# A change to a kernel

A Trainium2 kernel in raw Bass. Each change is traced through the code before it is run; then its result is given, and at the end why.

## The inputs

From the reference program:

~~~python
kernel_name = 'mk_flamingo_gated_d1_seqx_r4_29f8eb'
~~~

The reference program's inputs, by name, type and shape:

~~~text
x: float32 [4, 512, 256]
ctx_1024: float32 [4, 512, 256]
g_xattn: float32 [1]
g_ffn: float32 [1]
L0_xattn_Wq: float32 [256, 256]
L0_xattn_bq: float32 [256]
L0_xattn_Wk: float32 [256, 256]
L0_xattn_bk: float32 [256]
L0_xattn_Wv: float32 [256, 256]
L0_xattn_bv: float32 [256]
L0_xattn_Wo: float32 [256, 256]
L0_xattn_bo: float32 [256]
L0_ffn_router_w: float32 [8, 256]
L0_ffn_router_b: float32 [8]
L0_ffn_expert_w: float32 [8, 256, 256]
L0_ffn_expert_b: float32 [8, 256]
~~~

## The kernel

This version passes the check below. Parts that the changes do not touch are left out, as marked.

~~~python
from contextlib import ExitStack
import numpy as np
import concourse.bass as bass
from concourse import mybir
P = 128
B, L, D = 4, 512, 256
H, DK = 16, 16
E = 8
S = L // P
C = D // P
G = 4
J = 64
HC = P // DK
ROWS = B * H
PAIR = 2 * H
TILES = 2 * S
BLOCKS = TILES + E - 1
PAIRS = (BLOCKS + 1) // 2
RING = 3
TOPK = 6
EPS = 1e-5
F32 = mybir.dt.float32
# ... lines 23 to 25 left out
ALU = mybir.AluOpType
ACT = mybir.ActivationFunctionType
AX_X = mybir.AxisListType.X
SMALL = dict(hones=HC, crow=P, idn=P, order=E, parts=2, rb=E, gates=2, bias=D, rw=C * E, eb=D)
TABLES = dict(before=P, ones=P, step=E, lower=E * E, number=BLOCKS)
PER_ROUND = dict(
    stats_ok=S, aggr_ok=S, var_ok=1, ln_ok=1, rs_ok=1, newton_ok=4, xn_ok=S, half_ok=1, xc_ok=3,
    chalf_ok=1, cc_ok=3, xspec_done=C, cspec_done=C, xhi_ok=C, xlo_ok=C, chi_ok=C, clo_ok=C,
    q_done=C, k_done=C, k_ok=C, m_ok=3 * C, prod0_ok=2, prod_ok=1, sum_done=1, v_done=C, v_ok=C,
    wspec_done=C, n_ok=3 * C, vp0_ok=2, vp_ok=1, y_done=2, y_ok=2, even_done=1, odd_done=1, res1_ok=2, res2_ok=2,
    stats2_ok=S, aggr2_ok=S, var2_ok=1, ln2_ok=1, rs2_ok=1, newton2_ok=4, xn2_ok=S,
    turned_done=C, t_ok=C, logit_done=1, ebias_done=S, bias_ok=S,
# ... lines 38 to 41 left out
    cspec_ok=1, corr_done=1, corr_ok=1, top_ok=1, topi_ok=1, lasti_ok=1, wmax_ok=1, exp_ok=1, keep1_ok=1, keep2_ok=1,
    keep3_ok=1, wsum_ok=1, wr_ok=1, w_ok=1, wt_done=1, wt_ok=1, whalf_ok=1, wc_ok=3, wf_done=1, wfhi_ok=1, wflo_ok=1)
ONCE = """table_in small_in wqk_in wvo_in inv_in cnt_in pick_in ew_in gate_ok cleared tables_in scattered0 scattered1 out_done tables_ok whi_ok wlo_ok pick_ok
    ewhi_ok ewlo_ok ebhi_ok eblo_ok ebpart_ok eb_ok zero_ok""".split()
def after(name, r, k=None):
    n = PER_ROUND[name]
    return r * n + (n if k is None else k)
# ... lines 49 to 52 left out
    def angle(times, freqs):
        return 2 * np.pi * ((times[:, None] * freqs[None, :]) % L) / L
# ... lines 55 to 77 left out
def build(nc, x, ctx, wqk, wvo, ew, fwd_table, inv_table, small_in, counts, head_pick, sort_tables, out):
    es = ExitStack()
    with es:
        def sb(name, shape, dt=F32):
            return es.enter_context(nc.sbuf_tensor(name, shape, dt))
        bank = [es.enter_context(nc.psum_tensor(f"bank{n}", [P, 512], F32)) for n in range(8)]
        x_spec_ps = bank[0:2]
        c_spec_ps = [bank[2:4], bank[6:8], bank[0:2], bank[0:2]]
        q_ps = bank[2:4]
        k_ps = v_ps = bank[4:6]
        corr_spec_ps = bank[6]
        corr_ps = bank[7]
        wt_ps = bank[7]
        wf_ps = bank[7]
        wspec_ps = bank[0:2]
        y_ps = [bank[2:4], bank[4:6]] * 2
        even_ps = [bank[2], bank[4]] * 2
        odd_ps = [bank[3], bank[5]] * 2
        turned_ps = bank[6]
        logit_ps = bank[7][:, 0:TILES * E]
        rank_ps = bank[7][:, P:P + (TILES + 1) * E]
        mt_ps = bank[0][:, 0:2 * P]
        ebias_ps = bank[0:2]
        block_ps = [bank[n] for n in (2, 3, 6)]
        expert_ps = [bank[n] for n in (4, 5, 7)]
        fwd = sb("fwd", [P, 6 * P])
        inv = sb("inv", [P, G, L])
# ... lines 105 to 195 left out
        gathered = [[es.enter_context(nc.semaphore(f"gathered{r}_{t}")) for t in range(TILES)] for r in range(2)]
        sorted_x = [nc.dram_tensor(f"sorted_x{r}", (BLOCKS * P, D), F32, kind="Internal").ap() for r in range(2)]
        sorted_y = [nc.dram_tensor(f"sorted_y{r}", (BLOCKS * P, D), F32, kind="Internal").ap() for r in range(2)]
        s = {n: es.enter_context(nc.semaphore(n)) for n in (*PER_ROUND, *ONCE)}
        x_in = [es.enter_context(nc.semaphore(f"x_in{b}")) for b in range(B)]
        c_in = [es.enter_context(nc.semaphore(f"c_in{b}")) for b in range(B)]
        block = es.enter_context(nc.Block())
        def wait(eng, name, r, k=None):
            if after(name, r, k) > 0:
                eng.wait_ge(s[name], after(name, r, k))
        def f32(t):
            return t.bitcast(F32)
        @block.sync
        def _(sp):
            def load_x(b):
                sp.dma_start(x_sb[:, b], x[b].rearrange("(s p) d -> p s d", p=P)).then_inc(x_in[b], 16)
            def load_context(b):
                wait(sp, "cc_ok", b - 2)
                sp.dma_start(ctx_sb[:, b % 2], ctx[b].rearrange("(s p) d -> p s d", p=P)).then_inc(c_in[b], 16)
# ... lines 215 to 253 left out
            def context(b):
                p = b % 2
                pool.wait_ge(c_in[b], 16)
                wait(pool, "cspec_done", b - 2)
                pool.tensor_tensor(cc[:, p, 2:4], ctx_sb[:, p, 0:2], ctx_sb[:, p, 2:4], ALU.subtract).then_inc(s["cc_ok"], 1)
                pool.tensor_tensor(chalf[:, :, :], ctx_sb[:, p, 0:2], ctx_sb[:, p, 2:4], ALU.add).then_inc(s["chalf_ok"], 1)
                wait(pool, "chalf_ok", b)
                pool.tensor_tensor(cc[:, p, 0], chalf[:, 0], chalf[:, 1], ALU.add).then_inc(s["cc_ok"], 1)
                pool.tensor_tensor(cc[:, p, 1], chalf[:, 0], chalf[:, 1], ALU.subtract).then_inc(s["cc_ok"], 1)
                wait(pool, "cc_ok", b)
            def weights_low(n):
                pool.wait_ge(s["whi_ok"], n + 1)
                pool.tensor_tensor(w_lo[:, n], w_raw[:, n], f32(w_hi[:, n]), ALU.subtract).then_inc(s["wlo_ok"], 1)
            def spectra(m):
                return m.rearrange("p c g r j -> p (c g) r j")
            def real(b, a, done, op):
                a, o = spectra(a[:, :, :, :, :]), spectra(prod[:, b % 2])
                pool.tensor_tensor(o[:, :, 0], a[:, :, 0], a[:, :, 1], op).then_inc(s[done], 1)
            def ends(b, done):
                pool.tensor_copy(prod[:, b % 2, :, 0, :, 0], m1[:, :, 0, :, 0]).then_inc(s[done], 1)
            def correlate(b):
                wait(pool, "sum_done", b - 2)
                wait(pool, "m_ok", b)
                real(b, m1, "prod0_ok", ALU.add)
                m, o = spectra(m2[:, :, :, :, :]), spectra(prod[:, b % 2])
                pool.tensor_tensor(o[:, :, 1], m[:, :, 1], m[:, :, 0], ALU.subtract).then_inc(s["prod0_ok"], 1)
                wait(pool, "prod0_ok", b)
                ends(b, "prod_ok")
            def convolve(b):
                wait(pool, "sum_done", B - 1) if b < 2 else wait(pool, "y_done", b - 2)
                wait(pool, "n_ok", b)
                real(b, m1, "vp0_ok", ALU.subtract)
                wait(pool, "vp0_ok", b)
                ends(b, "vp_ok")
            def scatter(r):
                pool.wait_ge(s["cleared"], 32)
                wait(pool, "index_ok", r)
                for t in range(TILES):
                    wait(pool, "xn2_ok", 2 * r + t // S)
                    pool.indirect_dma_start(sorted_x[r], bass.IndirectOffsetOnAxis(index[:, r, t:t + 1], 0),
                                            xn2[2 * r + t // S][:, t % S], None).then_inc(s[f"scattered{r}"], 16)
            def gather(r):
                for k in range(4):
                    wait(pool, f"stored{k}", r)
                for t in range(TILES):
                    pool.indirect_dma_start(yg[r][t], None, sorted_y[r],
                                            bass.IndirectOffsetOnAxis(index[:, r, t:t + 1], 0)).then_inc(gathered[r][t], 16)
# ... lines 301 to 322 left out
            def log_root(b, var_ok, ln_ok, rs_ok):
                wait(act, var_ok, b)
                act.activation(root[:, b % 2, 1], root[:, b % 2, 0], ACT.Ln).then_inc(s[ln_ok], 1)
                wait(act, ln_ok, b)
                act.activation(root[:, b % 2, 2], root[:, b % 2, 1], ACT.Exp, scale=-0.5).then_inc(s[rs_ok], 1)
            def normalise(p, dst, src, done, tiles=range(S)):
                for t in tiles:
                    act.activation(dst(t), src(t), ACT.Identity, bias=root[:, p, 4, t:t + 1], scale=root[:, p, 3, t:t + 1]).then_inc(s[done], 1)
            def normalise_x(b):
                wait(act, "newton_ok", b)
                wait(act, "xc_ok", b - 1)
                normalise(b % 2, lambda t: xn[:, t], lambda t: x_sb[:, b, t], "xn_ok", range(2 if b < 2 else S))
            def normalise_tokens(b):
                wait(act, "newton2_ok", b)
                normalise(b % 2, lambda t: xn2[b][:, t], lambda t: x_sb[:, b, t], "xn2_ok")
            def split_weight(n):
                act.copy(w_hi[:, n], w_raw[:, n]).then_inc(s["whi_ok"], 1)
            def split_experts(ks):
                for k in ks:
                    act.copy(ew_hi[:, k], ew_raw[:, k]).then_inc(s["ewhi_ok"], 1)
            def x_spectrum(b):
                wait(act, "q_done", b - 2)
                for c in range(C):
                    wait(act, "xspec_done", b, c + 1)
                    act.copy(x_hi[:, b % 2, c], x_spec_ps[c][:, :]).then_inc(s["xhi_ok"], 1)
            def c_spectrum(b):
                for c in range(C):
                    wait(act, "cspec_done", b, c + 1)
                    act.copy(c_hi[:, b, c], c_spec_ps[b][c][:, :]).then_inc(s["chi_ok"], 1)
            def k_out(b):
                wait(act, "m_ok", b - 1)
                for c in range(C):
                    wait(act, "k_done", b, c + 1)
                    act.copy(k_sb[:, c], k_ps[c][:, :]).then_inc(s["k_ok"], 1)
            def v_out(b):
                for c in range(C):
                    wait(act, "v_done", b, c + 1)
                    act.copy(v_sb[:, b, c], v_ps[c][:, :]).then_inc(s["v_ok"], 1)
            def exponentials(r):
                wait(act, "top_ok", r)
                act.mul(last[:, 1:2], top[:, 0:1], -1.0 / DK).then_inc(s["wmax_ok"], 1)
                wait(act, "wmax_ok", r)
                act.activation(ex, corr, ACT.Exp, bias=last[:, 1:2], scale=1.0 / DK).then_inc(s["exp_ok"], 1)
            def weights_out(r):
                wait(act, "wf_done", r)
                wait(act, "wspec_done", 2 * r - 1)
                act.copy(wf_hi[:, :], wf_ps[0:PAIR, :]).then_inc(s["wfhi_ok"], 1)
            def y_out(b):
                wait(act, "odd_done", b - 2)
                wait(act, "cc_ok", B - 1)
                for h in range(2):
                    wait(act, "y_done", b, h + 1)
                    act.copy(y_sb[:, b % 2, 2 * h:2 * h + 2], y_ps[b][h][:, :].rearrange("p (g d) -> p g d", g=2)).then_inc(s["y_ok"], 1)
            def tokens_out(b):
                wait(act, "m_ok", B - 1)
                wait(act, "w_ok", 1)
                wait(act, "logit_done", b - 2)
                for c in range(C):
                    wait(act, "turned_done", b, c + 1)
                    act.copy(t_sb[b % 2][:, c], turned_ps[:, :]).then_inc(s["t_ok"], 1)
            def tables_out():
                act.wait_ge(s["tables_in"], 16)
                act.copy(counters, tables[:, 0:2 * P].rearrange("p (k m) -> p k m", k=2)).then_inc(s["tables_ok"], 1)
            def router(b):
                wait(act, "shift_ok", b)
                act.activation(lg[:, 2], lg[:, 1], ACT.Exp).then_inc(s["prob_ok"], 1)
            def masks_out(r):
                wait(act, "mt_done", r)
                wait(act, "ebias_done", 2 * r - 1)
                act.copy(mt[:, :, :], mt_ps.rearrange("p (b t) -> p b t", b=2)).then_inc(s["mt_ok"], 1)
            def blocks_out(r, k):
                wait(act, "block_turned", r, k + 1)
                wait(act, "block_done", r, k - 3) if k >= 4 else wait(act, "block_done", r - 1, PAIRS - 3 + k)
                n = min(2, BLOCKS - 2 * k) * D
                act.copy(b_hi[:, k % 4, 0:n], block_ps[k % RING][:, 0:n]).then_inc(s["bhi_ok"], 1)
            def products_out(r, k):
                wait(act, "block_done", r, k + 1)
                wait(act, f"stored{k % 4}", r, 16) if k >= 4 else wait(act, f"stored{k}", r - 1)
                n = min(2, BLOCKS - 2 * k)
                act.copy(ys[:, k % 4, 0:n * D], expert_ps[k % RING][:, 0:n * D]).then_inc(s["y_out_ok"], 1)
                wait(act, "y_out_ok", r, k + 1)
                act.dma_start(sorted_y[r][2 * k * P:(2 * k + n) * P].rearrange("(n p) d -> p n d", p=P),
                              ys[:, k % 4, 0:n * D].rearrange("p (n d) -> p n d", n=n)).then_inc(s[f"stored{k % 4}"], 16)
# ... lines 406 to 479 left out
        def _(dve):
            def variances(src, b, stats_ok, aggr_ok, var_ok):
                for t in range(S):
                    dve.bn_stats(stats[:, t], src(t)).then_inc(s[stats_ok], 1)
                wait(dve, stats_ok, b)
                for t in range(S):
                    dve.bn_aggr(mv[:, b % 2, t], stats[:, t]).then_inc(s[aggr_ok], 1)
                wait(dve, aggr_ok, b)
                dve.tensor_scalar(root[:, b % 2, 0], mv[:, b % 2, :, 1], EPS, None, ALU.add).then_inc(s[var_ok], 1)
            def roots(b, rs_ok, newton_ok):
                wait(dve, rs_ok, b)
                steps = root[:, b % 2]
                dve.scalar_tensor_tensor(steps[:, 1], steps[:, 2], -0.5, steps[:, 2], ALU.mult, ALU.mult).then_inc(s[newton_ok], 1)
                wait(dve, newton_ok, b, 1)
                dve.tensor_tensor(steps[:, 1], steps[:, 1], steps[:, 0], ALU.mult).then_inc(s[newton_ok], 1)
                wait(dve, newton_ok, b, 2)
                dve.scalar_tensor_tensor(steps[:, 3], steps[:, 1], 1.5, steps[:, 2], ALU.add, ALU.mult).then_inc(s[newton_ok], 1)
                wait(dve, newton_ok, b, 3)
                dve.scalar_tensor_tensor(steps[:, 4], mv[:, b % 2, :, 0], -1.0, steps[:, 3], ALU.mult, ALU.mult).then_inc(s[newton_ok], 1)
            def x_statistics(b):
                dve.wait_ge(x_in[b], 16)
                wait(dve, "xn_ok", b - 2)
                variances(lambda t: x_sb[:, b, t], b, "stats_ok", "aggr_ok", "var_ok")
            def x_roots(b):
                roots(b, "rs_ok", "newton_ok")
                if b < 2:
                    wait(dve, "newton_ok", b)
                    for t in range(2, S):
                        dve.tensor_scalar(xn[:, t], x_sb[:, b, t], mv[:, b, t, 0:1], root[:, b, 3, t:t + 1],
                                          ALU.subtract, ALU.mult).then_inc(s["xn_ok"], 1)
            def x_combinations(b):
                p = b % 2
                wait(dve, "xspec_done", b - 2)
                wait(dve, "xn_ok", b)
                dve.tensor_tensor(half[:, :, :], xn[:, 0:2], xn[:, 2:4], ALU.add).then_inc(s["half_ok"], 1)
                dve.tensor_tensor(xc[:, p, 2:4], xn[:, 0:2], xn[:, 2:4], ALU.subtract).then_inc(s["xc_ok"], 1)
                wait(dve, "half_ok", b)
                dve.tensor_tensor(xc[:, p, 0], half[:, 0], half[:, 1], ALU.add).then_inc(s["xc_ok"], 1)
                dve.tensor_tensor(xc[:, p, 1], half[:, 0], half[:, 1], ALU.subtract).then_inc(s["xc_ok"], 1)
                wait(dve, "xc_ok", b)
            def x_low(b):
                for c in range(C):
                    wait(dve, "xhi_ok", b, c + 1)
                    dve.tensor_tensor(x_lo[:, b % 2, c], x_spec_ps[c][:, :], f32(x_hi[:, b % 2, c]), ALU.subtract).then_inc(s["xlo_ok"], 1)
            def c_low(b):
                for c in range(C):
                    wait(dve, "chi_ok", b, c + 1)
                    dve.tensor_tensor(c_lo[:, b, c], c_spec_ps[b][c][:, :], f32(c_hi[:, b, c]), ALU.subtract).then_inc(s["clo_ok"], 1)
            def products(c, a_ps, k, done):
                a = a_ps[:, :].rearrange("p (g r j) -> p g r j", g=G, r=2)
                k = k.rearrange("p (g r j) -> p g r j", g=G, r=2)
                dve.tensor_tensor(m1[:, c], a, k, ALU.mult).then_inc(s[done], 1)
                dve.tensor_tensor(m2[:, c, :, 0], a[:, :, 0], k[:, :, 1], ALU.mult).then_inc(s[done], 1)
                dve.tensor_tensor(m2[:, c, :, 1], a[:, :, 1], k[:, :, 0], ALU.mult).then_inc(s[done], 1)
            def correlate(b):
                wait(dve, "prod_ok", b - 1)
                for c in range(C):
                    wait(dve, "k_ok", b, c + 1)
                    wait(dve, "q_done", b, c + 1)
                    products(c, q_ps[c], k_sb[:, c], "m_ok")
# ... lines 540 to 553 left out
            def split_experts(ks):
                for k in ks:
                    dve.wait_ge(s["ewhi_ok"], k + 1)
                    dve.tensor_tensor(ew_lo[:, k], ew_raw[:, k], f32(ew_hi[:, k]), ALU.subtract).then_inc(s["ewlo_ok"], 1)
            def correlation_spectra(r):
                wait(dve, "sum_done", 2 * r + 1)
                wait(dve, "w_ok", r - 1)
                dve.tensor_copy(corr_spec, corr_spec_ps[:, 0:G * ROWS].rearrange("p (g r) -> p g r", g=G)
                                [:, :, r * PAIR:(r + 1) * PAIR]).then_inc(s["cspec_ok"], 1)
            def rank(r):
# ... lines 564 to 587 left out
            def weight_combinations(r):
                wait(dve, "wt_done", r)
                dve.tensor_copy(wt, wt_ps[:, 0:S * PAIR].rearrange("p (s r) -> p s r", s=S)).then_inc(s["wt_ok"], 1)
                wait(dve, "wt_ok", r)
                dve.tensor_tensor(whalf, wt[:, 0:2], wt[:, 2:4], ALU.add).then_inc(s["whalf_ok"], 1)
                dve.tensor_tensor(wc[:, 2:4], wt[:, 0:2], wt[:, 2:4], ALU.subtract).then_inc(s["wc_ok"], 1)
                wait(dve, "whalf_ok", r)
                dve.tensor_tensor(wc[:, 0], whalf[:, 0], whalf[:, 1], ALU.add).then_inc(s["wc_ok"], 1)
                dve.tensor_tensor(wc[:, 1], whalf[:, 0], whalf[:, 1], ALU.subtract).then_inc(s["wc_ok"], 1)
                wait(dve, "wc_ok", r)
            def weights_low(r):
                wait(dve, "wfhi_ok", r)
                wait(dve, "wspec_done", 2 * r - 1)
                dve.tensor_tensor(wf_lo[:, :], wf_ps[0:PAIR, :], f32(wf_hi[:, :]), ALU.subtract).then_inc(s["wflo_ok"], 1)
            def split_biases():
                dve.wait_ge(s["ebhi_ok"], 1)
                dve.tensor_tensor(eb_lo, eb_raw, f32(eb_sb[:, :]), ALU.subtract).then_inc(s["eblo_ok"], 1)
                dve.wait_ge(s["eblo_ok"], 1)
                dve.tensor_scalar(eb_lo, eb_lo, parts[:, 1:2], None, ALU.mult).then_inc(s["ebpart_ok"], 1)
                dve.wait_ge(s["ebpart_ok"], 1)
                dve.scalar_tensor_tensor(eb_sb[:, :], f32(eb_sb[:, :]), parts[:, 0:1], eb_lo, ALU.mult, ALU.add).then_inc(s["eb_ok"], 1)
            def residual(b):
                wait(dve, "even_done", b)
                dve.wait_ge(s["gate_ok"], 2)
                for n in range(2):
                    dve.scalar_tensor_tensor(x_sb[:, b, 2 * n:2 * n + 2], even_ps[b][:, :].rearrange("p (s d) -> p s d", s=2), tg[:, 0:1],
                                             x_sb[:, b, 2 * n:2 * n + 2], ALU.mult, ALU.add).then_inc(s["res1_ok"], 1)
                wait(dve, "res1_ok", b)
                wait(dve, "odd_done", b)
                for n, k in ((0, 0), (1, 2)):
                    dve.scalar_tensor_tensor(x_sb[:, b, 2 * n:2 * n + 2], odd_ps[b][:, :].rearrange("p (s d) -> p s d", s=2), tg[:, k:k + 1],
                                             x_sb[:, b, 2 * n:2 * n + 2], ALU.mult, ALU.add).then_inc(s["res2_ok"], 1)
            def token_variances(b):
                wait(dve, "res2_ok", b)
                wait(dve, "xn_ok", B - 1)
                wait(dve, "xn2_ok", b - 2)
                variances(lambda t: x_sb[:, b, t], b, "stats2_ok", "aggr2_ok", "var2_ok")
            def router(r):
                def wide(t):
                    return t.unsqueeze(2).to_broadcast([P, TILES, E])
# ... lines 628 to 631 left out
                dve.tensor_reduce(col[:, 0], lg[:, 0], AX_X, ALU.max).then_inc(s["lmax_ok"], 1)
                wait(dve, "lmax_ok", r)
                dve.tensor_tensor(lg[:, 1], lg[:, 0], wide(col[:, 0]), ALU.subtract).then_inc(s["shift_ok"], 1)
                wait(dve, "shift_ok", r)
                dve.scalar_tensor_tensor(lg[:, 3], lg[:, 1], 0.0, order.unsqueeze(1).to_broadcast([P, TILES, E]),
                                         ALU.is_equal, ALU.mult).then_inc(s["first_ok"], 1)
                wait(dve, "first_ok", r)
                dve.tensor_reduce(col[:, 3], lg[:, 3], AX_X, ALU.max).then_inc(s["big_ok"], 1)
                wait(dve, "big_ok", r)
                dve.wait_ge(s["tables_ok"], 1)
                wait(dve, "rank_done", r - 1)
                dve.tensor_tensor(chosen.rearrange("p (t e) -> p t e", e=E), lg[:, 3], wide(col[:, 3]), ALU.is_equal).then_inc(s["mask_ok"], 1)
                dve.wait_ge(s["zero_ok"], 2)
                for k in range(2):
                    dve.tensor_tensor(mask.rearrange("p b s e -> p (b s) e")[:, r * TILES:(r + 1) * TILES, k * E:(k + 1) * E],
                                      lg[:, 3], wide(col[:, 3]), ALU.is_equal).then_inc(s["mask_ok"], 1)
            def probabilities(r):
                wait(dve, "prob_ok", r)
                dve.tensor_reduce(col[:, 1], lg[:, 2], AX_X, ALU.add).then_inc(s["psum_ok"], 1)
                wait(dve, "psum_ok", r)
                dve.reciprocal(col[:, 2], col[:, 1]).then_inc(s["rden_ok"], 1)
                wait(dve, "rden_ok", r)
                dve.tensor_scalar(cw[:, 2 * r:2 * r + 2].rearrange("p b s -> p (b s)"), col[:, 2], tg[:, 1:2], None, ALU.mult).then_inc(s["cw_ok"], 1)
            def slots(r):
                def square(t, axis):
                    return t.unsqueeze(axis).to_broadcast([P, E, E])
                n = rank_sb[:, TILES * E:]
                cells = grid[:, 0:E * E].rearrange("p (a e) -> p a e", a=E)
                owners = grid.rearrange("p (n e) -> p n e", n=BLOCKS)
                taken = mask.rearrange("p b s e -> p (b s) e")[:, r * TILES:(r + 1) * TILES, 0:E]
                wait(dve, "mask_ok", r)
                wait(dve, "rank_done", r)
                dve.tensor_copy(rank_sb, rank_ps).then_inc(s["slot_ok"], 1)
                wait(dve, "slot_ok", r, 1)
                dve.tensor_tensor(cells, square(n, 2), square(table["step"], 1), ALU.is_gt).then_inc(s["slot_ok"], 1)
                wait(dve, "slot_ok", r, 2)
                dve.tensor_reduce(nblocks[:, 0], cells, AX_X, ALU.add).then_inc(s["slot_ok"], 1)
                wait(dve, "slot_ok", r, 3)
                dve.tensor_tensor(cells, square(nblocks[:, 0], 1), table["lower"].rearrange("p (a e) -> p a e", a=E), ALU.mult).then_inc(s["slot_ok"], 1)
                wait(dve, "slot_ok", r, 4)
                dve.tensor_reduce(nblocks[:, 1], cells, AX_X, ALU.add).then_inc(s["slot_ok"], 1)
                wait(dve, "slot_ok", r, 5)
                dve.scalar_tensor_tensor(cells, square(nblocks[:, 1], 1), float(P), rank_sb[:, 0:TILES * E].rearrange("p (t e) -> p t e", t=TILES),
                                         ALU.mult, ALU.add).then_inc(s["slot_ok"], 1)
                dve.tensor_tensor(nblocks[:, 2], nblocks[:, 1], nblocks[:, 0], ALU.add).then_inc(s["slot_ok"], 1)
                wait(dve, "slot_ok", r, 7)
                dve.tensor_tensor(cells, cells, taken, ALU.mult).then_inc(s["slot_ok"], 1)
                wait(dve, "slot_ok", r, 8)
                dve.tensor_reduce(slot[:, :], cells, AX_X, ALU.add).then_inc(s["slot_ok"], 1)
                wait(dve, "slot_ok", r, 9)
                dve.tensor_copy(index[:, r], slot[:, :]).then_inc(s["index_ok"], 1)
                dve.tensor_tensor(owners, nblocks[:, 2].unsqueeze(1).to_broadcast([P, BLOCKS, E]),
                                  table["number"].unsqueeze(2).to_broadcast([P, BLOCKS, E]), ALU.is_le).then_inc(s["slot_ok"], 1)
                wait(dve, "slot_ok", r, 10)
                dve.tensor_reduce(whose[:, :], owners, AX_X, ALU.add).then_inc(s["owner_ok"], 1)
                wait(dve, "owner_ok", r)
                dve.tensor_scalar(whose_int[:, r, 0:BLOCKS], whose[:, :], float(E - 1), None, ALU.min).then_inc(s["expert_ok"], 1)
            def biases(b):
                wait(dve, "cw_ok", b // 2)
                for t in range(S):
                    wait(dve, "ebias_done", b, t // 2 * 2 + 2)
                    dve.scalar_tensor_tensor(x_sb[:, b, t], ebias_ps[t // 2][:, t % 2 * D:t % 2 * D + D], cw[:, b, t:t + 1],
                                             x_sb[:, b, t], ALU.mult, ALU.add).then_inc(s["bias_ok"], 1)
            def blocks_low(r, k):
                wait(dve, "bhi_ok", r, k + 1)
                n = min(2, BLOCKS - 2 * k) * D
                dve.tensor_tensor(b_lo[:, k % 4, 0:n], block_ps[k % RING][:, 0:n], f32(b_hi[:, k % 4, 0:n]), ALU.subtract).then_inc(s["blo_ok"], 1)
            def add_products(r):
                for t in range(TILES):
                    b = 2 * r + t // S
                    wait(dve, "bias_ok", b, t % S + 1)
                    dve.wait_ge(gathered[r][t], 16)
                    dve.scalar_tensor_tensor(x_sb[:, b, t % S], yg[r][t], cw[:, b, t % S:t % S + 1], x_sb[:, b, t % S],
                                             ALU.mult, ALU.add).then_inc(s["sum_ok"], 1)
            x_statistics(0)
            x_roots(0)
            x_combinations(0)
            x_statistics(1)
            x_roots(1)
            x_statistics(2)
            x_combinations(1)
            x_low(0)
            x_roots(2)
            c_low(0)
            x_low(1)
            x_combinations(2)
            c_low(1)
            x_statistics(3)
            correlate(0)
            x_roots(3)
            split_experts(range(0, 2))
            x_low(2)
            x_combinations(3)
            c_low(2)
            split_experts(range(2, 4))
            correlate(1)
            split_experts(range(4, C * E // 2))
            x_low(3)
            c_low(3)
            correlation_spectra(0)
            rank(0)
            correlate(2)
            weight_combinations(0)
            split_biases()
            correlate(3)
            weights_low(0)
            convolve(0)
            correlation_spectra(1)
            convolve(1)
            rank(1)
            weight_combinations(1)
            residual(0)
            weights_low(1)
            token_variances(0)
            roots(0, "rs2_ok", "newton2_ok")
            convolve(2)
            residual(1)
            token_variances(1)
            convolve(3)
            roots(1, "rs2_ok", "newton2_ok")
            residual(2)
            token_variances(2)
            roots(2, "rs2_ok", "newton2_ok")
            router(0)
            residual(3)
            token_variances(3)
            slots(0)
            roots(3, "rs2_ok", "newton2_ok")
            probabilities(0)
            biases(0)
            router(1)
            biases(1)
            slots(1)
            probabilities(1)
            for k in range(PAIRS):
                blocks_low(0, k)
                if k == 3:
                    biases(2)
                if k == 6:
                    biases(3)
            for k in range(PAIRS):
                blocks_low(1, k)
            add_products(0)
            add_products(1)
        @block.tensor
        def _(pe):
            matmul = nc.tensor.matmul
            def keep_clock(ps, n):
                for _ in range(n):
                    matmul(ps[:, 0:P], zero[:, :], zero[:, :], start=True, stop=True)
            def transform(ps, rows, part, done):
                matmul(ps[0:rows, 2 * P:], part(2), fwd[:, 2 * P:4 * P], start=True, stop=False)
                matmul(ps[0:rows, 2 * P:], part(3), fwd[:, 4 * P:6 * P], start=False, stop=True)
                matmul(ps[0:rows, 0:P], part(0), fwd[:, 0:P], start=True, stop=True)
                matmul(ps[0:rows, P:2 * P], part(1), fwd[:, P:2 * P], start=True, stop=True).then_inc(s[done], 1)
            def project(ps, n, m, hi, lo, hi_ok, lo_ok, b, done):
                cols = slice(m * P, (m + 1) * P)
                for c in range(C):
                    wait(pe, hi_ok, b, c + 1)
                    matmul(ps[:, :], w_hi[:, n, c, cols], hi[:, c], start=(c == 0), stop=False)
                for c in range(C):
                    matmul(ps[:, :], w_lo[:, n, c, cols], hi[:, c], start=False, stop=False)
                for c in range(C):
                    wait(pe, lo_ok, b, c + 1)
                    matmul(ps[:, :], w_hi[:, n, c, cols], lo[:, c], start=False, stop=False)
                row = slice(32 * n, 32 * n + 1)
                matmul(ps[:, 0:2], bias[row, cols], crow[row, 0:2], start=False, stop=True).then_inc(s[done], 1)
            def x_spectrum(b):
                wait(pe, "xc_ok", b)
                for c in range(C):
                    wait(pe, "xlo_ok", b - 1, c + 1) if b < 3 else wait(pe, "clo_ok", b - 1, c + 1)
                    transform(x_spec_ps[c], P, lambda k: xc[:, b % 2, k, c * P:(c + 1) * P], "xspec_done")
            def c_spectrum(b):
                wait(pe, "cc_ok", b)
                for c in range(C):
                    if b >= 2:
                        wait(pe, "xlo_ok", b, c + 1)
                    transform(c_spec_ps[b][c], P, lambda k: cc[:, b % 2, k, c * P:(c + 1) * P], "cspec_done")
            def k_spectrum(b):
                for m in range(C):
                    if b >= 1:
                        wait(pe, "k_ok", b - 1, m + 1)
                    if b >= 2:
                        wait(pe, "v_ok", b - 2, m + 1)
                    project(k_ps[m], 1, m, c_hi[:, b], c_lo[:, b], "chi_ok", "clo_ok", b, "k_done")
            def q_spectrum(b):
                for m in range(C):
                    wait(pe, "clo_ok", 0, m + 1) if b == 0 else wait(pe, "m_ok", b - 1, 3 * m + 3)
                    project(q_ps[m], 0, m, x_hi[:, b % 2], x_lo[:, b % 2], "xhi_ok", "xlo_ok", b, "q_done")
            def v_spectrum(b):
                for m in range(C):
                    wait(pe, "k_ok", (1, 2, 3, 3)[b], m + 1)
                    wait(pe, "v_ok", b - 1, m + 1)
                    project(v_ps[m], 2, m, c_hi[:, b], c_lo[:, b], "chi_ok", "clo_ok", b, "v_done")
            def head_sums(b):
                wait(pe, "prod_ok", b)
                wait(pe, "clo_ok", 1)
                if b == 2:
                    wait(pe, "cspec_ok", 0)
                for c in range(C):
                    for g in range(G):
                        col = g * ROWS + b * H + c * HC
                        mm = matmul(corr_spec_ps[:, col:col + HC], prod[:, b % 2, c, g].rearrange("p r j -> p (r j)"), hones,
                                    start=True, stop=True)
                mm.then_inc(s["sum_done"], 1)
            def correlations(r):
                pe.wait_ge(s["inv_in"], 16)
                wait(pe, "cspec_ok", r)
                wait(pe, "wflo_ok", r - 1)
                for g in range(G):
                    mm = matmul(corr_ps[0:PAIR, :], corr_spec[:, g], inv[:, g], start=(g == 0), stop=(g == G - 1))
                mm.then_inc(s["corr_done"], 1)
            def turn_weights(r):
                wait(pe, "w_ok", r)
                for q in range(S):
                    mm = nc.tensor.transpose(wt_ps[:, q * PAIR:(q + 1) * PAIR], w_sb[:, q * P:(q + 1) * P], idn[0:PAIR, 0:PAIR])
                mm.then_inc(s["wt_done"], 1)
            def weight_spectrum(r):
                wait(pe, "wc_ok", r)
                transform(wf_ps, PAIR, lambda k: wc[:, k], "wf_done")
            def spread_weights(b):
                pe.wait_ge(s["pick_ok"], 1)
                wait(pe, "wflo_ok", b // 2)
                for c in range(C):
                    wait(pe, "n_ok", b - 1, 3 * c + 3)
                    matmul(wspec_ps[c][:, :], pick[:, b % 2, c], wf_hi[:, :], start=True, stop=False)
                    matmul(wspec_ps[c][:, :], pick[:, b % 2, c], wf_lo[:, :], start=False, stop=True).then_inc(s["wspec_done"], 1)
            def output_spectrum(b):
                wait(pe, "vp_ok", b)
                for h in range(2):
                    if b == 1:
                        wait(pe, "v_ok", B - 1, h + 1)
                    elif b >= 2:
                        wait(pe, ("res1_ok", "res2_ok")[h], b - 2)
                    for g in (2 * h, 2 * h + 1):
                        ps = y_ps[b][h][:, g % 2 * D:g % 2 * D + D]
                        for c in range(C):
                            mm = matmul(ps, prod[:, b % 2, c, g].rearrange("p r j -> p (r j)"), w_raw[:, 3, c],
                                        start=(c == 0), stop=(g > 0 and c == C - 1))
                        if g == 0:
                            mm = matmul(ps, crow[96:97, :], bias[96:97, :], start=False, stop=True)
                    mm.then_inc(s["y_done"], 1)
            def back_to_time(b):
                for h, (ps, done) in enumerate(((even_ps[b], "even_done"), (odd_ps[b], "odd_done"))):
                    wait(pe, "y_ok", b, h + 1)
                    for n in range(2):
                        for g in (2 * h, 2 * h + 1):
                            mm = matmul(ps[:, n * D:(n + 1) * D], inv[:, g, n * P:(n + 1) * P], y_sb[:, b % 2, g],
                                        start=(g == 2 * h), stop=(g == 2 * h + 1))
                    mm.then_inc(s[done], 1)
            def turn_tokens(b, c):
                wait(pe, "xn2_ok", b)
                wait(pe, "t_ok", b, c) if c else wait(pe, "t_ok", b - 1)
                for t in range(S):
                    mm = nc.tensor.transpose(turned_ps[:, t * P:(t + 1) * P], xn2[b][:, t, c * P:(c + 1) * P], idn)
                mm.then_inc(s["turned_done"], 1)
            def logits(b):
                wait(pe, "wflo_ok", 1)
                if b == 2:
                    wait(pe, "lg_ok", 0)
                    wait(pe, "slot_ok", 0, 1)
                wait(pe, "t_ok", b)
                for t in range(S):
                    col = (b % 2 * S + t) * E
                    for c in range(C):
                        mm = matmul(logit_ps[:, col:col + E], t_sb[b % 2][:, c, t * P:(t + 1) * P], rw_raw[:, c], start=(c == 0), stop=(c == C - 1))
                mm.then_inc(s["logit_done"], 1)
            def ranks(r):
                ps = rank_ps.rearrange("p (t e) -> p t e", e=E)
                marks = chosen.rearrange("p (t e) -> p t e", e=E)
                wait(pe, "mask_ok", r, 1)
                matmul(rank_ps, zero[:, :], tables[:, 0:(TILES + 1) * E], start=True, stop=False)
                matmul(ps[:, 0:TILES], counters[:, 0], marks, start=False, stop=False)
                for t in range(TILES):
                    mm = matmul(ps[:, t + 1:], counters[:, 1], marks[:, t].unsqueeze(1).to_broadcast([P, TILES - t, E]),
                                start=False, stop=(t == TILES - 1))
                mm.then_inc(s["rank_done"], 1)
            def turn_masks(r):
                wait(pe, "n_ok", B - 1)
                wait(pe, "bias_ok", 2 * r - 1)
                wait(pe, "mask_ok", r)
                for n in range(2):
                    mm = nc.tensor.transpose(mt_ps[:, n * P:(n + 1) * P], mask[:, 2 * r + n].rearrange("p s e -> p (s e)"), idn)
                mm.then_inc(s["mt_done"], 1)
            def expert_biases(b):
                wait(pe, "bias_ok", b - 1)
                wait(pe, "mt_ok", b // 2)
                pe.wait_ge(s["eb_ok"], 1)
                for t in range(S):
                    rows = slice(32 * t, 32 * t + 32)
                    if t % 2:
                        wait(pe, "ebias_done", b, t)
                    matmul(ebias_ps[t // 2][:, t % 2 * D:t % 2 * D + D], mt[rows, b % 2], eb_sb[rows, :], start=True, stop=True).then_inc(s["ebias_done"], 1)
            def experts_of_blocks(r):
                wait(pe, "expert_ok", r)
                _, whose = nc.values_load_multi_w_load_instructions(whose_int[0:1, r, 0:BLOCKS], engines=[pe.engine], min_val=0, max_val=E - 1,
                                                                    skip_runtime_bounds_check_because="a minimum bounds it")
                return whose
            def turn_blocks(r, k):
                if k >= RING:
                    wait(pe, "blo_ok", r, k - RING + 1)
                else:
                    wait(pe, "res2_ok", 2)
                    wait(pe, "t_ok", B - 1)
                    wait(pe, "blo_ok", r - 1)
                for n in range(2 * k, min(2 * k + 2, BLOCKS)):
                    wait(pe, f"xs_in{n // 4 % 2}", r, 16 * (n // 8 + 1))
                    for c in range(C):
                        mm = nc.tensor.transpose(block_ps[k % RING][:, (n % 2 * C + c) * P:(n % 2 * C + c + 1) * P],
                                                 xs[:, n % 8, c * P:(c + 1) * P], idn)
                mm.then_inc(s["block_turned"], 1)
            def experts(r, k, whose):
                wait(pe, "bhi_ok", r, k + 1)
                wait(pe, "blo_ok", r, k + 1)
                wait(pe, "y_out_ok", r, k - 2) if k >= RING else wait(pe, "y_out_ok", r - 1)
                if r == 0 and k < RING:
                    wait(pe, "res2_ok", 3)
                    wait(pe, "slot_ok", 1, 1)
                for n in range(2 * k, min(2 * k + 2, BLOCKS)):
                    def part(t, c):
                        return t[:, k % 4, (n % 2 * C + c) * P:(n % 2 * C + c + 1) * P]
                    def weight(w, c):
                        w = w[:, :, :].rearrange("p k (e d) -> p (k e) d", d=D)
                        return w[:, bass.ds(whose[n] + c * E, 1)].rearrange("p a d -> p (a d)")
                    terms = [(part(a, c), weight(w, c)) for c in range(C) for a, w in ((b_hi, ew_hi), (b_hi, ew_lo), (b_lo, ew_hi))]
                    for i, (a, w) in enumerate(terms):
                        mm = matmul(expert_ps[k % RING][:, n % 2 * D:n % 2 * D + D], a, w, start=(i == 0), stop=(i == len(terms) - 1))
                mm.then_inc(s["block_done"], 1)
            pe.wait_ge(s["zero_ok"], 1)
            keep_clock(bank[7], 24)
            pe.wait_ge(s["table_in"], 16)
            x_spectrum(0)
            c_spectrum(0)
            keep_clock(bank[7], 10)
            x_spectrum(1)
            pe.wait_ge(s["small_in"], 16)
            pe.wait_ge(s["wlo_ok"], 2)
            k_spectrum(0)
            c_spectrum(1)
            q_spectrum(0)
            x_spectrum(2)
            k_spectrum(1)
            c_spectrum(2)
            q_spectrum(1)
            x_spectrum(3)
            head_sums(0)
            pe.wait_ge(s["ewlo_ok"], C * E // 2)
            pe.wait_ge(s["wlo_ok"], 3)
            v_spectrum(0)
            c_spectrum(3)
            head_sums(1)
            k_spectrum(2)
            correlations(0)
            q_spectrum(2)
            v_spectrum(1)
            turn_weights(0)
            k_spectrum(3)
            q_spectrum(3)
            weight_spectrum(0)
            head_sums(2)
            spread_weights(0)
            v_spectrum(2)
            head_sums(3)
            spread_weights(1)
            correlations(1)
            v_spectrum(3)
            output_spectrum(0)
            turn_weights(1)
            back_to_time(0)
            weight_spectrum(1)
            output_spectrum(1)
            spread_weights(2)
            back_to_time(1)
            turn_tokens(0, 0)
            turn_tokens(0, 1)
            spread_weights(3)
            output_spectrum(2)
            logits(0)
            back_to_time(2)
            output_spectrum(3)
            turn_tokens(1, 0)
            back_to_time(3)
            turn_tokens(1, 1)
            logits(1)
            turn_tokens(2, 0)
            ranks(0)
            turn_tokens(2, 1)
            turn_masks(0)
            expert_biases(0)
            logits(2)
            turn_tokens(3, 0)
            turn_tokens(3, 1)
            logits(3)
            expert_biases(1)
            whose = [experts_of_blocks(0)]
            ranks(1)
            turn_masks(1)
            for r in range(2):
                turn_blocks(r, 0)
                turn_blocks(r, 1)
                for k in range(PAIRS):
                    if k + 2 < PAIRS:
                        turn_blocks(r, k + 2)
                    experts(r, k, whose[r])
                    if r == 0 and k == 1:
                        expert_biases(2)
                    if r == 0 and k == 4:
                        expert_biases(3)
                if r == 0:
                    whose.append(experts_of_blocks(1))
_INS = ("x", "ctx", "wqk", "wvo", "ew", "fwd_table", "inv_table", "small_in", "counts", "head_pick", "sort_tables")
def kernel(x, ctx_1024, g_xattn, g_ffn, L0_xattn_Wq, L0_xattn_bq, L0_xattn_Wk, L0_xattn_bk, L0_xattn_Wv, L0_xattn_bv,
           L0_xattn_Wo, L0_xattn_bo, L0_ffn_router_w, L0_ffn_router_b, L0_ffn_expert_w, L0_ffn_expert_b):
    import concourse.bacc as _bacc
    from concourse.bass_utils import run_bass_kernel_spmd as _run
    def turned(w):
        w = np.asarray(w)
        return w.T.reshape(C, P, w.shape[0]).transpose(1, 0, 2)
    fwd_table, inv_table = dft_tables()
    experts = np.asarray(L0_ffn_expert_w).transpose(2, 0, 1).reshape(C, P, E, D).transpose(1, 0, 2, 3).reshape(P, C * E // 2, 2 * D)
    wqk, wvo = (np.stack([turned(a), turned(b)], 1) for a, b in ((L0_xattn_Wq, L0_xattn_Wk), (L0_xattn_Wv, L0_xattn_Wo)))
    rows = np.arange(P)
    everywhere = lambda a: np.broadcast_to(np.asarray(a).reshape(1, -1), (P, np.asarray(a).size))
    attention_biases = np.repeat(np.stack([np.asarray(a) for a in (L0_xattn_bq, L0_xattn_bk, L0_xattn_bv, L0_xattn_bo)]), P // 4, 0)
    small = dict(
        hones=rows[:, None] // DK == np.arange(HC)[None],
        crow=everywhere(L * (rows == 0)),
        idn=np.eye(P),
        order=everywhere(np.arange(E, 0, -1)),
        parts=np.stack([rows % 32 // E == 0, rows % 32 // E == 1], 1),
        rb=everywhere(L0_ffn_router_b),
        gates=np.concatenate([everywhere(g_xattn), everywhere(g_ffn)], 1),
        bias=attention_biases,
        rw=turned(L0_ffn_router_w).reshape(P, C * E),
        eb=np.tile(np.asarray(L0_ffn_expert_b), (P // E, 1)))
    small = np.concatenate([small[n].astype(np.float32) for n in SMALL], 1)
    counts = np.broadcast_to(np.arange(L, dtype=np.float32), (PAIR, L))
    heads = np.arange(PAIR)[:, None, None, None] == np.arange(2)[:, None, None] * H + np.arange(C)[:, None] * HC + rows // DK
    head_pick = heads.reshape(PAIR, 2 * C * P).astype(np.float32)
    sort_tables = dict(
        before=rows[:, None] < rows,
        ones=np.ones((P, P)),
        step=everywhere(P * np.arange(E)),
        lower=everywhere(np.arange(E)[None] < np.arange(E)[:, None]),
        number=everywhere(np.arange(BLOCKS)))
    sort_tables = np.concatenate([sort_tables[n].astype(np.float32) for n in TABLES], 1)
    arrays = dict(zip(_INS, (x, ctx_1024, wqk, wvo, experts, fwd_table, inv_table, small, counts, head_pick, sort_tables)))
    arrays = {n: np.ascontiguousarray(a) for n, a in arrays.items()}
    nc = _bacc.Bacc("TRN2", target_bir_lowering=False, num_devices=1)
    aps = {n: nc.dram_tensor(n + "_dram", a.shape, mybir.dt.from_np(a.dtype), kind="ExternalInput").ap() for n, a in arrays.items()}
    out = nc.dram_tensor("out_dram", (B, L, D), F32, kind="ExternalOutput").ap()
    build(nc, **aps, out=out)
    r = _run(nc, [{n + "_dram": a for n, a in arrays.items()}], core_ids=[0])
    return r.results[0]["out_dram"]
~~~

## The check

Each version is built for the chip and then run in the instruction-level simulator with its race detector on. The run must end, and the outputs must be finite and agree with the reference within bounds. A version can fail by a data race, a semaphore race, a deadlock, NaN or inf, wrong values, a read of memory that it has not written, or a refusal by the build. The simulator fills memory that was never written with NaN and refuses most reads of bytes that still belong to an earlier tile. The race detector takes semaphore waits and drains, with what follows from them, as order. Queue order serves between TensorE's matmuls and transposes, except in the row-tile case below; on another engine it does not order a compute instruction's write after an earlier compute instruction's read, whatever the distance. It also counts as data races, when nothing orders them, two engines on one PSUM bank and 32-partition quadrant, reads included; two matmuls from different row tiles of one tiling mode into one bank and quadrant; and two Pool instructions in which different Q7 cores both read or both write the same 16 partitions, the cores being counted from each operand's start partition. A wait on an engine's compute instruction covers its earlier compute instructions. Most reads of SBUF or PSUM bytes last written under another tensor's name are refused, padding included.

## Change 1, to the kernel above

~~~diff
--- before.py
+++ after.py
@@ -829,6 +829,7 @@
                 if b == 2:
                     wait(pe, "cspec_ok", 0)
                 for c in range(C):
+                    keep_clock(corr_spec_ps[:, G * ROWS:], 2)
                     for g in range(G):
                         col = g * ROWS + b * H + c * HC
                         mm = matmul(corr_spec_ps[:, col:col + HC], prod[:, b % 2, c, g].rearrange("p r j -> p (r j)"), hones,
@@ -1019,8 +1020,12 @@
             turn_masks(0)
             expert_biases(0)
             logits(2)
+            wait(pe, "res2_ok", 2)
+            keep_clock(bank[2], 5)
             turn_tokens(3, 0)
+            keep_clock(bank[2], 4)
             turn_tokens(3, 1)
+            keep_clock(bank[2], 4)
             logits(3)
             expert_biases(1)
             whose = [experts_of_blocks(0)]
~~~

### Trace

1. The diff.
- Hunk 1, in `head_sums(b)`: two dummy matmuls per c into bank 6. `keep_clock` slices `ps[:, 0:P]` of `corr_spec_ps[:, G * ROWS:]`, and G*ROWS = 4*64 = 256, so the target is columns 256 to 383, 128 partitions. It reads `zero` and increments nothing.
- Hunk 2, in the TensorE schedule: a new `wait(pe, "res2_ok", 2)`, then 5, 4 and 4 dummy matmuls into bank 2, columns 0 to 127, around `turn_tokens(3, 0)` and `turn_tokens(3, 1)`.

2. Operands. Output [128, 128] fp32 lies inside one bank, since 384 ≤ 512. `zero` is already ordered by `pe.wait_ge(s["zero_ok"], 1)` at the head of the queue. Both writes go under the names bank6 and bank2. Nothing here is illegal.

3. Hunk 1, columns. Do the dummies overwrite sums? `col = g * ROWS + b * H + c * HC`. For b=0, c=0, g=0 it is 0; for b=2, c=1, g=1 it is 64+32+8 = 104; for b=3, c=1, g=3 it is 248, ending at 256. The ranges are disjoint, and `correlation_spectra` reads only `corr_spec_ps[:, 0:G * ROWS]`.

4. Hunk 1, written-bits. The Trainium skill, "PSUM — Partial Sum Buffer", states that a first matmul clears the bits, not the data, over the whole bank. Every `head_sums` matmul is `start=True, stop=True`, so no open group in bank 6 loses a partial sum. The earlier `c_spectrum(1)` group finished before in queue order.

5. Hunk 1, earlier readers of bank 6. `c_spec_ps[1] = bank[6:8]` is read by ScalarE `c_spectrum(1)` and VectorE `c_low(1)`. `wait(pe, "clo_ok", 1)` stands before the loop and needs 1*2+2 = 4, both chunks of `c_low(1)`. Each of those waited on `chi_ok`, so the ScalarE copies are covered too.

6. Hunk 1, `correlation_spectra` on VectorE, trip by trip.
- r=0 waits `sum_done` ≥ 2. That increment sits on the last matmul of `head_sums(1)`, and the dummies for b=0 and b=1 come before it. The Trainium skill, "TensorE: Matmul & The Clock Gate", states that matmuls start and end in program order.
- b=2 has `wait(pe, "cspec_ok", 0)` ahead of the `for c` loop, so its dummies follow the r=0 copy. b=3 inherits that wait on the same queue.
- r=1 waits `sum_done` ≥ 4, carried by the last real matmul of b=3, which follows both dummy pairs.
- `mm` is local to `head_sums`; `keep_clock` does not rebind it, so the increment stays where it was.
Every dummy falls between the same waits and the same increment as the real matmuls.

7. Hunk 2, last users of bank 2. `y_ps[2] = bank[2:4]`, `even_ps[2] = bank[2]`, `odd_ps[2] = bank[3]`; b=3 uses banks 4 and 5. Could a dummy meet a reader?
- ScalarE `y_out(2)` reads bank 2 for h=0; `back_to_time(2)` already waited `y_ok` for b=2, h+1 = 1 and 2.
- VectorE `residual(2)` reads `even_ps[2]` and increments `res1_ok`, then does `wait(dve, "res1_ok", b)` before the two `res2_ok` instructions.
- The new wait needs `res2_ok` ≥ 2*2+2 = 6. Only VectorE increments it, two per residual, so 6 means `residual(2)` has ended, its bank 2 reads included.
- `correlate(3)` read `q_ps` earlier on VectorE, so the same wait covers it.
Zeros land only on consumed data.

8. Can the new wait block for ever? `residual(2)` needs `even_done` and `odd_done` ≥ 3, from `back_to_time(2)`, issued well before `logits(2)`. Its predecessors on VectorE precede `router(0)`, and `logits(2)` just ahead already waits `lg_ok` 0 and `slot_ok` 0, 1, the latter from `slots(0)`, which comes after `residual(2)` in VectorE's list. No cycle arises, and the value 6 is also waited on in `turn_blocks`.

9. Next users of bank 2. `block_ps[0]` is written by `turn_blocks(0, 0)` later on TensorE, and ScalarE `blocks_out(0, 0)` waits `block_turned` ≥ 1, an increment issued after all 13 dummies. With n = 2*256 = 512 the transposes rewrite columns 0 to 511 before that read.

10. Neighbours and row tiles. The dummies are full 128-row matmuls. `expert_biases(0)` uses 32-row tiles but writes banks 0 and 1; the one-row bias matmuls into bank 2 were consumed by waited readers. The neighbouring transposes go to bank 6 and `logits` to bank 7, so the bits cleared in bank 2 concern neither. `convolve`, `rank` and `router` are partly left out; no printed line has them reading bank 2 or bank 6.

11. Weighing. No printed access is left unordered, no read value changes, and no count moves. The riskiest new access is the b=2 dummy write into bank 6 against the VectorE copy of `correlation_spectra(0)`, closed by `wait(pe, "cspec_ok", 0)`. Next is the bank 2 write against `residual(2)`, closed by the added `wait(pe, "res2_ok", 2)`. The version should pass.

Verdict before the run: it passes the check (chance of passing: 90 in 100).

### Result

The version passed the check.

## Why change 1 passed

A near version failed with a data race:

~~~text
PsumBankConflict: PSUM bank conflict (core 0): DVE READ(bank6) and the earlier PE WRITE(bank6) both use PSUM bank 6, partitions 0-31, and nothing orders them: the earlier instruction is PE instruction #192 and engine DVE is only synchronized with PE instructions through #190.
Prior Instruction I-1644 :  PE Matmult out=[dt.float32@bank6_set+256:[[512, 128], [1, 128]]] in=[dt.float32@zero_set:[[128, 128], [1, 128]], dt.float32@zero_set:[[128, 128], [1, 128]]] start_tensor_calc=True stop_tensor_calc=True tile_size=(128, 128) tile_position=(0, 0) 
[cut]
~~~

From that version to this one:

~~~diff
--- before.py
+++ after.py
@@ -830,9 +830,9 @@
                     wait(pe, "cspec_ok", 0)
                 for c in range(C):
+                    keep_clock(corr_spec_ps[:, G * ROWS:], 2)
                     for g in range(G):
                         col = g * ROWS + b * H + c * HC
                         mm = matmul(corr_spec_ps[:, col:col + HC], prod[:, b % 2, c, g].rearrange("p r j -> p (r j)"), hones,
                                     start=True, stop=True)
-                    keep_clock(corr_spec_ps[:, G * ROWS:], 2)
                 mm.then_inc(s["sum_done"], 1)
             def correlations(r):
@@ -1021,6 +1021,10 @@
             expert_biases(0)
             logits(2)
+            wait(pe, "res2_ok", 2)
+            keep_clock(bank[2], 5)
             turn_tokens(3, 0)
+            keep_clock(bank[2], 4)
             turn_tokens(3, 1)
+            keep_clock(bank[2], 4)
             logits(3)
             expert_biases(1)
~~~

The tightest place is the dummy write into bank 6 against the VectorE copy in `correlation_spectra`. That copy is ordered after the `head_sums` matmuls only by `wait(dve, "sum_done", 2 * r + 1)`, and `mm.then_inc(s["sum_done"], 1)` attaches to the last real matmul, wherever the line itself stands. Here `keep_clock(corr_spec_ps[:, G * ROWS:], 2)` precedes the `for g` loop, so all four dummies of a trip come before that matmul and the wait covers them. `wait(pe, "cspec_ok", 0)` keeps the b=2 and b=3 dummies behind the r=0 copy.

The near version placed the call after the `for g` loop; it also lacked the bank 2 hunk, which does not touch bank 6. The two dummies of c=1 then followed the incrementing matmul. The message fits: VectorE is synchronized through #190, and the write is #192, a `zero` by `zero` matmul at `bank6_set+256`. The cut message does not name the reader, but a count of matmuls identifies it. In the near version 180 matmuls precede `head_sums(1)`, c=0 adds four real and two dummy matmuls, the four real matmuls of c=1 end at 190, and its dummies are 191 and 192. The VectorE read of bank 6 that waits on the increment at 190 is `dve.tensor_copy(corr_spec, ...)` in `correlation_spectra(0)`.

The columns were disjoint, 256 to 383 against 0 to 255, which does not help. The deciding rule is in the message and in the Trainium skill, "PSUM — Partial Sum Buffer": two engines must be kept apart per bank and quadrant, and a different address in that bank still collides on trn2. Neither version was run on a chip.

The trace in hindsight. Step 6 decided it: every dummy comes before the matmul that carries `sum_done`, and the b=2 and b=3 dummies follow `cspec_ok`. Step 11 ranked the b=2 write first; the near run failed on the other edge, a dummy after the increment, which step 6 had closed. Step 3's disjoint columns rule out overwritten sums only, not a bank conflict. Step 7's cover of `correlate(3)` holds, but `convolve` is left out on VectorE, and step 10 rested on its unseen lines and on those of `rank` and `router`; the pass settles that doubt for the simulator.

To carry over. When filler matmuls are added into a PSUM bank that another engine reads, check that each one is issued before the matmul carrying the increment the reader waits on, and after the wait on the previous read. Unused columns of the same bank and quadrant give no protection.
